# A change to a kernel

A Trainium2 kernel in Tile for eight cores. Each change is traced through the code before it is run; then its result is given, and at the end why.

## The inputs

From the reference program:

~~~python
kernel_name = 'mk_macaron_d1_jaxref_r4_a3cb0b'
~~~

The reference program's inputs, by name, type and shape, before any split over the cores:

~~~text
L0_attn_x: bfloat16 [2, 2048, 256]
L0_attn_Wq: bfloat16 [256, 256]
L0_attn_bq: bfloat16 [256]
L0_attn_Wk: bfloat16 [256, 1024]
L0_attn_bk: bfloat16 [1024]
L0_attn_Wv: bfloat16 [256, 1024]
L0_attn_bv: bfloat16 [1024]
L0_attn_Wo: bfloat16 [1024, 256]
L0_attn_bo: bfloat16 [256]
L0_attn_Wc: bfloat16 [16, 64]
L0_ffn_W_r: bfloat16 [256, 256]
L0_ffn_W_k: bfloat16 [256, 256]
L0_ffn_W_v: bfloat16 [256, 256]
L0_ffn_mu_r: bfloat16 [256]
L0_ffn_mu_k: bfloat16 [256]
~~~

## The kernel

This version passes the check below.

~~~python
import numpy as np
from concourse import bass, mybir
bf16 = mybir.dt.bfloat16
f32 = mybir.dt.float32
AF = mybir.ActivationFunctionType
OP = mybir.AluOpType
ALL = ("core_a", "core_b", "hbm")
G8 = [list(range(8))]
EPS = 1e-5
def input_shard_spec():
    return {
        "L0_attn_x": ("core_a", None, None),
        "L0_attn_Wq": (None, ALL),
        "L0_attn_bq": (ALL,),
        "L0_attn_Wk": (None, ALL),
        "L0_attn_bk": (ALL,),
        "L0_attn_Wv": (None, ALL),
        "L0_attn_bv": (ALL,),
    }
def _select_table():
    t = np.zeros((8, 32, 8), np.float32)
    for c in range(8):
        b, r = divmod(c, 4)
        for i in range(4):
            k = 4 * i + r - 1
            if k >= 0:
                t[c, k, i] = 1.0
                t[c, 8 * (k // 4) + 4 * b + k % 4, 4 + i] = 1.0
    return t
def kernel(tc, ins, outs):
    nc = tc.nc
    x = ins["L0_attn_x"]
    W = {k: ins["L0_ffn_W_" + k] for k in "rkv"}
    table = nc.inline_tensor(_select_table(), name="halo_select")
    from contextlib import ExitStack
    with ExitStack() as es:
        cst = es.enter_context(tc.sbuf_pool(name="cst", bufs=1))
        sm = es.enter_context(tc.sbuf_pool(name="sm", bufs=8))
        wk = es.enter_context(tc.sbuf_pool(name="wk", bufs=4))
        pp = es.enter_context(tc.sbuf_pool(name="pp", bufs=5))
        ps_o = es.enter_context(tc.psum_pool(name="ps_o", bufs=2))
        es_x = es.enter_context(ExitStack())
        ps_x = es_x.enter_context(tc.psum_pool(name="ps_x", bufs=5))
        es.enter_context(tc.manual_schedule(engines={mybir.EngineType.PE}))
        def const(shape, dt, name):
            return cst.tile(shape, dt, name=name)
        wld = {k: const([128, 2, 256], bf16, "wld_" + k) for k in "rkv"}
        xb = const([128, 4, 256], bf16, "xb")
        xh = const([16, 256], bf16, "xh")
        sel32 = const([32, 8], f32, "sel32")
        mu = const([128, 2, 2], bf16, "mu")
        wq = const([128, 2, 32], bf16, "wq")
        wcp = const([128, 128], bf16, "wcp")
        bqp = const([128, 1], bf16, "bqp")
        bk = const([128, 1], bf16, "bk")
        wkk = const([128, 2, 128], bf16, "wkk")
        wv = const([128, 2, 128], bf16, "wv")
        wo = const([128, 8, 256], bf16, "wo")
        bvp = const([128, 128], bf16, "bvp")
        bo = const([1, 256], bf16, "bo")
        one1 = const([1, 128], bf16, "one1")
        xa = [const([128, 8, 256], bf16, f"xa{i}") for i in range(4)]
        yr = [const([128, 8, 128], bf16, f"yr{i}") for i in range(4)]
        og = [const([128, 8, 256], bf16, f"og{i}") for i in range(4)]
        hal = const([32, 256], bf16, "hal")
        qT = [[const([128, 512], bf16, f"qT{b}{i}") for i in range(4)] for b in range(2)]
        kT = [[const([128, 512], bf16, f"kT{b}{i}") for i in range(4)] for b in range(2)]
        V = [[const([128, 4, 2, 65], bf16, f"v{b}{i}") for i in range(4)] for b in range(2)]
        ident = const([128, 128], bf16, "ident")
        mhalf = const([128, 4], f32, "mhalf")
        dummy = const([128, 1], f32, "dummy")
        wz = const([128, 512], bf16, "wz")
        nc.vector.memset(wz[:], 0.0)
        nc.vector.memset(ident[:], 1.0)
        nc.vector.memset(mhalf[:], -0.5)
        for b in range(2):
            for i in (1, 2, 3):
                nc.vector.memset(kT[b][i][:], 0.0)
        nc.scalar.dma_start(out=wld["k"][:], in_=W["k"].rearrange("(a p) c -> p a c", p=128))
        nc.gpsimd.dma_start(out=mu[:, 1, :], in_=ins["L0_ffn_mu_k"].rearrange("(a p) -> p a", p=128))
        nc.gpsimd.dma_start(out=mu[:, 0, :], in_=ins["L0_ffn_mu_r"].rearrange("(a p) -> p a", p=128))
        nc.scalar.dma_start(out=xh[:], in_=x[0].rearrange("(k p) f -> k p f", p=128)[:, 127, :])
        pid = nc.sync.partition_id()
        rr = nc.sync.snap(pid % 4) if hasattr(nc.sync, "snap") else pid % 4
        xv = x[0].rearrange("(i q p) f -> q p i f", i=4, q=4, p=128)
        nc.sync.dma_start(out=xb[:, 0, :], in_=xv[bass.ds(rr, 1), :, 0, :].rearrange("o p f -> (o p) f"))
        nc.sync.dma_start(out=sel32[:], in_=table[bass.ds(pid, 1), :, :].rearrange("o p f -> (o p) f"))
        nc.scalar.dma_start(out=wld["r"][:], in_=W["r"].rearrange("(a p) c -> p a c", p=128))
        nc.sync.dma_start(out=wld["v"][:], in_=W["v"].rearrange("(a p) c -> p a c", p=128))
        nc.sync.dma_start(out=xb[:, 1:4, :], in_=xv[bass.ds(rr, 1), :, 1:4, :].rearrange("o p i f -> (o p) i f"))
        warm_t = ps_x.tile([128, 512], f32, tag="warm", bufs=1, name="warm")
        def warm(n, cols=512, out=None):
            for _ in range(n):
                nc.tensor.matmul((warm_t[:] if out is None else out)[:, 0:cols], lhsT=wz[:, 0:128], rhs=wz[:, 0:cols], start=True, stop=True,
                                 skip_group_check=True)
        warm(8)
        nc.gpsimd.affine_select(out=ident[:], in_=ident[:], pattern=[[-1, 128]], compare_op=OP.is_equal,
                                fill=0.0, base=0, channel_multiplier=1)
        nc.gpsimd.memset(wcp[:], 0.0)
        nc.gpsimd.memset(bqp[:], 0.0)
        wcT = const([128, 144], bf16, "wcT")
        wko = const([128, 2, 144], bf16, "wko")
        nc.gpsimd.memset(wcT[:, 128:144], 0.0)
        nc.gpsimd.memset(wko[:, :, 128:144], 0.0)
        nc.gpsimd.memset(one1[:], 1.0)
        for b in range(2):
            for i in range(4):
                nc.gpsimd.memset(V[b][i][:, :, :, 64:65], 1.0)
        nc.scalar.activation(dummy[:], mhalf[:, 0:1], AF.Exp)
        nc.sync.dma_start(out=wkk[:], in_=ins["L0_attn_Wk"].rearrange("(a p) c -> p a c", p=128))
        nc.sync.dma_start(out=wcp[16:32, 0:64], in_=ins["L0_attn_Wc"][:, :])
        nc.sync.dma_start(out=wcp[80:96, 64:128], in_=ins["L0_attn_Wc"][:, :])
        nc.sync.dma_start(out=wq[:], in_=ins["L0_attn_Wq"].rearrange("(a p) c -> p a c", p=128))
        bq_ = ins["L0_attn_bq"].rearrange("(h p o) -> h p o", h=2, o=1)
        nc.sync.dma_start(out=bqp[0:16, :], in_=bq_[0])
        nc.sync.dma_start(out=bqp[64:80, :], in_=bq_[1])
        nc.sync.dma_start(out=bk[:], in_=ins["L0_attn_bk"].rearrange("(p o) -> p o", o=1))
        nc.sync.dma_start(out=wv[:], in_=ins["L0_attn_Wv"].rearrange("(a p) c -> p a c", p=128))
        nc.sync.dma_start(out=bvp[:], in_=ins["L0_attn_bv"][:].partition_broadcast(128))
        nc.sync.dma_start(out=wo[:], in_=ins["L0_attn_Wo"].rearrange("(a p) c -> p a c", p=128))
        nc.sync.dma_start(out=bo[:], in_=ins["L0_attn_bo"].rearrange("(o f) -> o f", o=1))
        cc = es.enter_context(tc.collective(
            replica_groups=G8, sems=16,
            shared_outs=[t[:] for t in xa + yr + og] + [hal[:]]))
        sems = list(cc.sems)
        def bcast(dst, src, **kw):
            s = sems.pop(0)
            inc = cc.remote_dma_broadcast_einops(dst, src, remote_sem=s, **kw)
            cc.wait_inc(s, inc, acquire=[dst])
        x_open = [True]
        clock = [0.0]
        there = {}
        def arrive(i):
            there[i] = clock[0] + 3.4
        early = [True]
        def psum(shape, dt, name):
            if x_open[0]:
                return ps_x.tile(shape, dt, tag="x", name=name)
            return ps_o.tile(shape, dt, tag="o", name=name)
        def copy_out(dst, src):
            if early[0]:
                nc.scalar.copy(dst, src)
            else:
                nc.vector.tensor_copy(dst, src)
        def ln_stats(src, n):
            st = sm.tile([n, 6], f32, name="st", tag="st")
            nc.vector.bn_stats(st[:], src)
            mv = sm.tile([n, 2], f32, name="mv", tag="mv")
            nc.vector.bn_aggr(mv[:], st[:])
            ve = sm.tile([n, 1], f32, name="ve", tag="ve")
            nc.vector.tensor_scalar(ve[:], mv[:, 1:2], EPS, None, op0=OP.add)
            rs = sm.tile([n, 1], f32, name="rs", tag="rs")
            nc.gpsimd.tensor_tensor(rs[:], ve[:], mhalf[:n, 0:1], op=OP.pow)
            return mv, rs
        def ln_apply(src, dst, st):
            nc.vector.tensor_scalar(dst, src, st[0][:, 0:1], st[1][:], op0=OP.subtract, op1=OP.mult)
        def transposed(src):
            pt = psum([128, 2, 128], bf16, "ptx")
            for ct in range(2):
                nc.tensor.transpose(pt[:, ct, :], src[:, ct * 128:(ct + 1) * 128], ident[:])
            return pt
        wT = {}
        def ffn(xt, resid, out, halo=None):
            pk = psum([128, 2, 128], f32, "pk")
            for s in range(2):
                if s == 1 and halo is not None:
                    halo()
                for jt in range(2):
                    for ct in range(2):
                        nc.tensor.matmul(pk[:, jt, :], lhsT=wT["k"][s][:, ct, jt * 128:(jt + 1) * 128],
                                         rhs=xt[:, ct, 1 - s:129 - s], start=(s == 0 and jt == 0 and ct == 0),
                                         stop=(s == 1 and ct == 1), skip_group_check=True)
            rk = wk.tile([128, 2, 128], bf16, name="rk", tag="rk")
            if early[0]:
                nc.scalar.activation(rk[:], pk[:], AF.Relu)
            else:
                nc.vector.tensor_scalar(rk[:], pk[:], 0.0, None, op0=OP.max)
            if not early[0]:
                yield 0.55, 0
            pr = psum([128, 256], f32, "pr")
            n = 0
            for s in range(2):
                for ct in range(2):
                    nc.tensor.matmul(pr[:], lhsT=xt[:, ct, 1 - s:129 - s], rhs=wT["r"][s][:, ct, :],
                                     start=(n == 0), stop=(n == 3))
                    n += 1
            if early[0]:
                yield 0.8
            k2 = wk.tile([128, 2, 128], bf16, name="k2", tag="k2")
            nc.vector.tensor_tensor(k2[:], rk[:], rk[:], op=OP.mult)
            th = wk.tile([128, 256], f32, name="th", tag="th")
            nc.scalar.activation(th[:], pr[:], AF.Tanh, scale=0.5)
            if not early[0]:
                yield 0.55, 1.0
            pv = psum([128, 256], f32, "pv")
            for jt in range(2):
                nc.tensor.matmul(pv[:], lhsT=k2[:, jt, :], rhs=wT["v"][:, jt, :], start=(jt == 0), stop=(jt == 1))
            if early[0]:
                yield 0.3
            u = wk.tile([128, 256], f32, name="u", tag="u")
            nc.vector.scalar_tensor_tensor(u[:], th[:], 1.0, pv[:], op0=OP.add, op1=OP.mult)
            nc.vector.tensor_tensor(out, u[:], resid, op=OP.add)
        xnh = const([16, 256], bf16, "xnh")
        xt1 = [const([128, 2, 129], bf16, f"xt1_{i}") for i in range(4)]
        x1 = [const([128, 256], f32, f"x1_{i}") for i in range(4)]
        def stage1(i):
            st = ln_stats(xb[:, i, :], 128)
            yield 0
            xn = wk.tile([128, 256], bf16, name="xn", tag="xn")
            ln_apply(xb[:, i, :], xn[:], st)
            pt = transposed(xn)
            if early[0]:
                yield 0.1
            copy_out(xt1[i][:, :, 1:129], pt[:])
            yield 0.1, 0.8
            yield from ffn(xt1[i], xb[:, i, :], x1[i][:])
            st = ln_stats(x1[i][:], 128)
            if early[0]:
                yield 0
            xn2 = wk.tile([128, 256], bf16, name="xn2", tag="xn")
            ln_apply(x1[i][:], xn2[:], st)
            if not early[0]:
                yield 0.3, 3.2, 1.9
            pt = transposed(xn2)
            if early[0]:
                yield 0.1
            xs = wk.tile([128, 2, 128], bf16, name="xs", tag="xs")
            copy_out(xs[:], pt[:])
            bcast(xa[i][:], xs[:].rearrange("p a t -> p (a t)"), repeat="R p f -> S p R f")
            arrive(i)
        sel = const([32, 8], bf16, "sel")
        muf = const([128, 2, 2], f32, "muf")
        omu = const([128, 2, 2], f32, "omu")
        wT["v"] = const([128, 2, 256], bf16, "wvT")
        for k in "kr":
            wT[k] = (const([128, 2, 256], bf16, f"w{k}T1"), const([128, 2, 256], bf16, f"w{k}T2"))
        def weight_t(k):
            pt = ps_x.tile([128, 2, 256], bf16, tag="x", name="pt")
            for ct in range(2):
                for dt_ in range(2):
                    nc.tensor.transpose(pt[:, ct, dt_ * 128:(dt_ + 1) * 128],
                                        wld[k][:, dt_, ct * 128:(ct + 1) * 128], ident[:])
            return pt
        s1 = [stage1(i) for i in range(4)]
        sth = ln_stats(xh[:], 16)
        nc.vector.tensor_copy(muf[:, 1, :], mu[:, 1, :])
        nc.vector.tensor_scalar(omu[:, 1, :], mu[:, 1, :], -1.0, 1.0, op0=OP.mult, op1=OP.add)
        ptk = weight_t("k")
        for s, m_ in ((0, muf), (1, omu)):
            for ct in range(2):
                nc.scalar.activation(wT["k"][s][:, ct, :], ptk[:, ct, :], AF.Copy, scale=m_[:, 1, ct:ct + 1])
        warm(1)
        next(s1[0])
        ln_apply(xh[:], xnh[:], sth)
        nc.vector.tensor_copy(sel[:], sel32[:])
        nc.vector.tensor_copy(muf[:, 0, :], mu[:, 0, :])
        nc.vector.tensor_scalar(omu[:, 0, :], mu[:, 0, :], -1.0, 1.0, op0=OP.mult, op1=OP.add)
        ptr = weight_t("r")
        for ct in range(2):
            nc.scalar.activation(wT["r"][1][:, ct, :], ptr[:, ct, :], AF.Copy, scale=omu[:, 0, ct:ct + 1])
        ph = ps_x.tile([128, 2, 4], f32, tag="x", name="ph")
        for ct in range(2):
            nc.tensor.matmul(ph[:, ct, :], lhsT=xnh[:, ct * 128:(ct + 1) * 128], rhs=sel[0:16, 0:4],
                             start=True, stop=True)
        next(s1[0])
        for i in range(4):
            nc.vector.tensor_copy(xt1[i][:, :, 0:1], ph[:, :, i:i + 1])
        ptv = weight_t("v")
        next(s1[0])
        warm(2, 256)
        nc.vector.tensor_tensor(wT["r"][0][:], ptr[:], muf[:, 0, :].unsqueeze(2).to_broadcast([128, 2, 256]), op=OP.mult)
        nc.scalar.mul(wT["v"][:], ptv[:], 0.25)
        next(s1[1])
        next(s1[0])
        next(s1[0])
        wkT = const([128, 2, 128], bf16, "wkT")
        wcomb = const([128, 2, 128], bf16, "wcomb")
        bcomb = const([128, 1], f32, "bcomb")
        bkc = const([128, 1], f32, "bkc")
        def prep_q():
            pq = psum([128, 3, 128], bf16, "pq")
            for ct in range(2):
                nc.tensor.transpose(pq[:, ct, :], wkk[:, ct, :], ident[:])
            nc.tensor.transpose(pq[:, 2, :], wcp[:], ident[:])
            nc.scalar.copy(wkT[:], pq[:, 0:2, :])
            nc.scalar.copy(wcT[:, 0:128], pq[:, 2, :])
            yield
            pw = psum([128, 2, 128], f32, "pw")
            for ct in range(2):
                nc.tensor.matmul(pw[:, ct, :], lhsT=wkT[:, ct, :], rhs=wcT[:, 0:128], start=True, stop=True)
            nc.scalar.copy(wko[:, :, 0:128], pw[:])
            pb = psum([128, 2], f32, "pb")
            for s_ in range(2):
                nc.tensor.matmul(pb[:, s_:s_ + 1], lhsT=wcT[:, 16 * s_:16 * s_ + 128], rhs=bk[:], start=True, stop=True)
            nc.gpsimd.tensor_copy(wcomb[:], wko[:, :, 0:128])
            nc.gpsimd.tensor_copy(wcomb[:].rearrange("p a (h d) -> p a h d", h=2)[:, :, :, 0:16],
                                  wq[:].rearrange("p a (h d) -> p a h d", h=2))
            nc.scalar.activation(bcomb[:], pb[:, 0:1], AF.Identity, bias=bqp[:])
            nc.scalar.copy(bkc[:], pb[:, 1:2])
        Y = [const([128, 8, 128], bf16, f"Y{i}") for i in range(4)]
        rec = const([128, 2, 8, 4], f32, "rec")
        def project(b, i):
            if not x_open[0]:
                while i not in there:
                    yield 0, 0.5
                if there[i] > clock[0]:
                    yield 0, there[i] - clock[0]
            xv_ = xa[i][:].rearrange("p r (a t) -> p a r t", a=2)
            p_ = psum([128, 512], f32, "pqk")
            for ct in range(2):
                nc.tensor.matmul(p_[:], lhsT=wcomb[:, ct, :], rhs=xv_[:, ct, 4 * b:4 * b + 4, :],
                                 start=(ct == 0), stop=(ct == 1))
            nc.vector.tensor_scalar(qT[b][i][:], p_[:], bcomb[:], None, op0=OP.add)
            if i == 0:
                p_ = psum([128, 512], f32, "pk0")
                for ct in range(2):
                    nc.tensor.matmul(p_[:], lhsT=wko[:, ct, 16:144], rhs=xv_[:, ct, 4 * b:4 * b + 4, :],
                                     start=(ct == 0), stop=(ct == 1))
                nc.scalar.activation(kT[b][i][:], p_[:], AF.Identity, bias=bkc[:])
                yield 1.06, 0
            else:
                for h in range(2):
                    nc.sync.dma_start(out=kT[b][i][64 * h:64 * h + 16, :], in_=qT[b][i][64 * h + 16:64 * h + 32, :])
                yield 0.55, 0, 0.7
            p_ = psum([128, 4, 128], f32, "pvv")
            for q in range(4):
                for ct in range(2):
                    nc.tensor.matmul(p_[:, q, :], lhsT=xv_[:, ct, 4 * b + q, :], rhs=wv[:, ct, :],
                                     start=(ct == 0), stop=(ct == 1))
            nc.vector.tensor_tensor(V[b][i][:, :, :, 0:64], p_[:].rearrange("p q (h l) -> p q h l", h=2),
                                    bvp[:].rearrange("p (h l) -> p h l", h=2).unsqueeze(1).to_broadcast([128, 4, 2, 64]),
                                    op=OP.add)
            yield 0.55, 0, 0.6
        def out_proj(po, yT, kts=range(8)):
            for kt in kts:
                nc.tensor.matmul(po[:], lhsT=yT[:, kt, :], rhs=wo[:, kt, :], start=(kt == 0), stop=False)
            if kts[-1] == 7:
                nc.tensor.matmul(po[:], lhsT=one1[:], rhs=bo[:], start=False, stop=True)
        def finalize(i):
            tail = i == 3
            yT = wk.tile([128, 8, 128], bf16, name="yT", tag="yT")
            if tail:
                pts = [psum([128, 4, 128], bf16, "pty") for _ in range(2)]
                for z in range(2):
                    for kt in range(4):
                        nc.tensor.transpose(pts[z][:, kt, :], yr[i][:, 4 * z + kt, :], ident[:])
                nc.scalar.copy(yT[:, 0:4, :], pts[0][:])
                nc.vector.tensor_copy(yT[:, 4:8, :], pts[1][:])
                warm(3, 256, tail_t)
            else:
                for z in range(2):
                    if z:
                        yield 0.35, 0.3
                    pt = psum([128, 4, 128], bf16, "pty")
                    for kt in range(4):
                        nc.tensor.transpose(pt[:, kt, :], yr[i][:, 4 * z + kt, :], ident[:])
                    nc.vector.tensor_copy(yT[:, 4 * z:4 * z + 4, :], pt[:])
            yield 0.35, 0.9
            po = psum([128, 256], f32, "po")
            if tail:
                out_proj(po, yT)
            else:
                for z in range(3):
                    if z:
                        yield 0.45, 0, 0, True
                    out_proj(po, yT, [(0, 1, 2), (3, 4, 5), (6, 7)][z])
            x2 = wk.tile([128, 256], f32, name="x2", tag="x2")
            nc.vector.tensor_tensor(x2[:], po[:], x1[i][:], op=OP.add)
            st = ln_stats(x2[:], 128)
            xn3 = wk.tile([128, 256], bf16, name="xn3", tag="xn3")
            ln_apply(x2[:], xn3[:], st)
            if tail:
                warm(10, 256, tail_t)
            bcast(hal[8 * i:8 * i + 8, :], xn3[127:128, :], repeat="R p f -> S (R p) f")
            yield 0.45, 3.4, 1.7
            pt = transposed(xn3)
            xt = wk.tile([128, 2, 129], bf16, name="xt3", tag="xt3")
            copy_out(xt[:, :, 1:129], pt[:])
            if tail:
                warm(2, 256, tail_t)
            yield 0.2, 1.5
            def halo():
                ph = psum([128, 2, 1], f32, "ph3")
                n = 8 * (i + 1)
                for ct in range(2):
                    nc.tensor.matmul(ph[:, ct, :], lhsT=hal[0:n, ct * 128:(ct + 1) * 128],
                                     rhs=sel[0:n, 4 + i:5 + i], start=True, stop=True)
                nc.vector.tensor_copy(xt[:, :, 0:1], ph[:])
            ob = wk.tile([128, 256], bf16, name="ob", tag="ob")
            if not tail:
                halo()
                yield 0.05, 0.6
            yield from ffn(xt, x2[:], ob[:], halo=halo if tail else None)
            bcast(og[i][:], ob[:], repeat="R p f -> S p R f")
            for b in range(2):
                (nc.scalar if tail and b else nc.sync).dma_start(out=outs[0][b, 512 * i:512 * i + 512, :].rearrange("(r p) f -> p r f", p=128),
                                  in_=og[i][:, 4 * b:4 * b + 4, :])
        steps = [(b, g, p) for i in range(4) for b in range(2) for g in (2 * i, 2 * i + 1)
                 for p in [g] + list(range(g))]
        S_t, P_t, acc_t = {}, {}, {}
        def qk(t):
            b, g, p = steps[t]
            S = S_t[t] = ps_s.tile([128, 2, 512], f32, tag="S", name="S")
            for kt in range(2):
                d = 128 if (p == g and kt == 1) else 0
                ki, kq = divmod(2 * p + kt, 4)
                for h in range(2):
                    hs = slice(64 * h, 64 * h + 64)
                    nc.tensor.matmul(S[:, h, 256 * kt:256 * kt + 256 - d],
                                     lhsT=kT[b][ki][hs, kq * 128:(kq + 1) * 128],
                                     rhs=qT[b][g // 2][hs, 256 * (g % 2) + d:256 * (g % 2) + 256],
                                     start=True, stop=True)
        def softexp(t):
            b, g, p = steps[t]
            S = S_t.pop(t)
            P = P_t[t] = pp.tile([128, 2, 512], bf16, tag="P", name="P")
            n = 384 if p == g else 512
            nc.scalar.activation(P[:, :, 0:n], S[:, :, 0:n], AF.Exp, scale=0.125)
            if p == g:
                for kt in range(2):
                    nc.gpsimd.affine_select(out=P[:, :, 256 * kt:256 * kt + 128], in_=P[:, :, 256 * kt:256 * kt + 128],
                                            pattern=[[0, 2], [1, 128]], compare_op=OP.is_ge, fill=0.0,
                                            base=0, channel_multiplier=-1)
        units = [(b, g) for i in range(4) for b in range(2) for g in (2 * i, 2 * i + 1)]
        whole = set(units[:4] + units[-1:])
        def av(t):
            b, g, p = steps[t]
            P = P_t.pop(t)
            first, last = p == g, p == (g - 1 if g else 0)
            full = (b, g) in whole
            if first:
                z0 = units.index((b, g)) % 2
                acc_t[(b, g)] = [ps_a.tile([128, 2, 2, 65], f32, tag=f"acc{z}", name=f"acc{z}")
                                 for z in ([z0] if full else [0, 1])]
            acc = acc_t[(b, g)]
            for kt in range(2):
                ki, kq = divmod(2 * p + kt, 4)
                for h in range(2):
                    for qb in range(2):
                        if first and kt == 1 and qb == 0:
                            continue
                        col = 256 * kt + 128 * qb - (128 if first and kt == 1 else 0)
                        for z in range(len(acc)):
                            zs = slice(0, 128) if full else slice(64 * z, 64 * z + 64)
                            nc.tensor.matmul(acc[z][:, h, qb, :], lhsT=P[zs, h, col:col + 128],
                                             rhs=V[b][ki][zs, kq, h, :],
                                             start=(first and kt == 0 and h == 0 and qb == 0),
                                             stop=(last and kt == 1), skip_group_check=True)
            if last:
                if full:
                    u = acc[0]
                else:
                    lo = wk.tile([128, 2, 2, 65], f32, name="lo", tag="lo")
                    nc.vector.tensor_copy(lo[:], acc[0][:])
                    u = wk.tile([128, 2, 2, 65], f32, name="su", tag="su")
                    nc.vector.tensor_tensor(u[:], lo[:], acc[1][:], op=OP.add)
                rc = rec[:, b, g, :].rearrange("p (h q) -> p h q", h=2)
                nc.vector.reciprocal(rc, u[:, :, :, 64])
                i = g // 2
                s0 = 4 * b + 2 * (g % 2)
                nc.vector.tensor_tensor(
                    Y[i][:, s0:s0 + 2, :].rearrange("p q (h l) -> p h q l", h=2), u[:, :, :, 0:64],
                    rc.unsqueeze(3).to_broadcast([128, 2, 2, 64]), op=OP.mult)
        def hop(task):
            for c in task:
                return c
            return None
        def drain(task):
            for _ in task:
                pass
        pq_ = prep_q()
        hop(pq_)
        hop(s1[1])
        hop(s1[1])
        hop(s1[0])
        drain(pq_)
        hop(s1[1])
        hop(s1[2])
        hop(s1[0])
        hop(s1[0])
        hop(s1[1])
        hop(s1[1])
        hop(s1[2])
        hop(s1[2])
        hop(s1[2])
        warm(4, 256)
        proj = {(b, i): project(b, i) for i in range(4) for b in range(2)}
        hop(proj[(0, 0)])
        hop(s1[2])
        hop(s1[1])
        hop(s1[1])
        hop(s1[2])
        hop(s1[3])
        warm(3, 256)
        es_x.close()
        x_open[0] = False
        ps_s = es.enter_context(tc.psum_pool(name="ps_s", bufs=2))
        ps_a = es.enter_context(tc.psum_pool(name="ps_a", bufs=1))
        qk(0)
        softexp(0)
        class Task:
            def __init__(self, gen, due, ready=0.0):
                self.gen, self.due, self.ready = gen, due, ready
        first_step = {}
        for t, (b, g, p) in enumerate(steps):
            first_step.setdefault((b, g // 2), t)
        tasks = [Task(proj[(b, i)], first_step[(b, i)] - 5) for i in range(1, 4) for b in range(2)]
        tasks += [Task(s1[i], first_step[(0, i)] - 10) for i in (2, 3)]
        tasks.sort(key=lambda k: k.due)
        act_end = [0.0, 0.0]
        sends, starts = {}, {}
        def run(task):
            c = hop(task.gen)
            if c is None:
                tasks.remove(task)
                return
            cost, wait, dve, hold = c + (0, 0.5, False)[len(c) - 1:] if isinstance(c, tuple) else (c, 0, 0.5, False)
            alone[0] = task if hold else None
            clock[0] += cost
            vec[0] = max(vec[0], clock[0]) + dve
            task.ready = clock[0] + wait
        def background(t):
            switch = 0.22
            while True:
                for task in [alone[0]] if alone[0] else tasks:
                    if task.ready <= clock[0] and (clock[0] < act_end[1] and vec[0] < clock[0] + 0.7 or task.due - t < 8 and clock[0] < act_end[1] + 0.3):
                        clock[0] += switch
                        switch = 0.0
                        run(task)
                        break
                else:
                    return
        held = []
        vec = [0.0]
        alone = [None]
        for t in range(len(steps)):
            b, g, p = steps[t]
            if t + 1 < len(steps):
                b1, g1, p1 = steps[t + 1]
                if p1 == g1 and g1 % 2 == 0:
                    while alone[0]:
                        run(alone[0])
                    drain(s1[g1 // 2])
                    drain(proj[(b1, g1 // 2)])
                clock[0] = max(clock[0], act_end[0])
                qk(t + 1)
                clock[0] += 0.33
            if t:
                softexp(t)
            if t == 0:
                hop(proj[(0, 0)])
                hop(proj[(1, 0)])
                clock[0] += 1.6
            if t == 1:
                clock[0] -= 0.4
            if t == 2:
                hop(proj[(1, 0)])
                early[0] = False
                hop(s1[2])
                hop(s1[3])
                clock[0] += 1.2
            act_end = [act_end[1], max(act_end[1], clock[0] - 0.33) + (0.69 if p == g else 0.91)]
            for i in sends.pop(t, ()):
                bcast(yr[i][:], Y[i][:], rearrange="R p S f -> S p R f")
                tasks.append(Task(finalize(i), 1000 + i, clock[0] + 2.6))
            if t:
                hold = steps[t - 1][1] == steps[t - 1][2] and steps[t - 1][:2] not in whole
                if hold and t > 1:
                    background(t)
                for a_ in held + ([] if hold else [t - 1]):
                    clock[0] = max(clock[0], act_end[0] + 0.2)
                    av(a_)
                    clock[0] += 0.27
                    ub, ug, up = steps[a_]
                    if up == max(ug - 1, 0):
                        vec[0] = max(vec[0], clock[0]) + (0.45 if (ub, ug) in whole else 1.1)
                held = [t - 1] if hold else []
                bb, gg, pp_ = steps[t - 1]
                if bb == 1 and gg % 2 == 1 and pp_ == gg - 1 and gg < 7:
                    sends[t + 2] = [gg // 2]
                if not hold and t > 1:
                    background(t)
        av(len(steps) - 1)
        bcast(yr[3][:], Y[3][:], rearrange="R p S f -> S p R f")
        tasks.sort(key=lambda k: k.due)
        for task in tasks:
            drain(task.gen)
        tail_t = ps_s.tile([128, 2, 512], f32, tag="S", name="tail_t")[:, 0, :]
        warm(10, 256, tail_t)
        early_tail = True
        drain(finalize(3))
~~~

## The check

Each version is built for the chip and then run in the instruction-level simulator with its race detector on. The run must end, and the outputs must be finite and agree with the reference within bounds. A version can fail by a data race, a semaphore race, a deadlock, NaN or inf, wrong values, a read of memory that it has not written, or a refusal by the build. The simulator fills memory that was never written with NaN and refuses most reads of bytes that still belong to an earlier tile. Tile gives a tile its slot at its first write; tiles of one tag take their slots in the order in which the code first writes them, while other ready work may be reordered; a deadlock over slots is found when the kernel is built. The race detector takes semaphore waits and drains, with what follows from them, as order. Queue order serves between TensorE's matmuls and transposes, except in the row-tile case below; on another engine it does not order a compute instruction's write after an earlier compute instruction's read, whatever the distance. It also counts as data races, when nothing orders them, two engines on one PSUM bank and 32-partition quadrant, reads included; two matmuls from different row tiles of one tiling mode into one bank and quadrant; and two Pool instructions in which different Q7 cores both read or both write the same 16 partitions, the cores being counted from each operand's start partition. A wait on an engine's compute instruction covers its earlier compute instructions. Most reads of SBUF or PSUM bytes last written under another tensor's name are refused, padding included.

## Change 1, to the kernel above

~~~diff
--- before.py
+++ after.py
@@ -15,7 +15,6 @@
         "L0_attn_Wk": (None, ALL),
         "L0_attn_bk": (ALL,),
         "L0_attn_Wv": (None, ALL),
-        "L0_attn_bv": (ALL,),
     }
 def _select_table():
     t = np.zeros((8, 32, 8), np.float32)
@@ -56,8 +55,9 @@
         wkk = const([128, 2, 128], bf16, "wkk")
         wv = const([128, 2, 128], bf16, "wv")
         wo = const([128, 8, 256], bf16, "wo")
-        bvp = const([128, 128], bf16, "bvp")
+        bvc = const([128, 8], bf16, "bvc")
         bo = const([1, 256], bf16, "bo")
+        bo2 = const([1, 256], bf16, "bo2")
         one1 = const([1, 128], bf16, "one1")
         xa = [const([128, 8, 256], bf16, f"xa{i}") for i in range(4)]
         yr = [const([128, 8, 128], bf16, f"yr{i}") for i in range(4)]
@@ -116,7 +116,7 @@
         nc.sync.dma_start(out=bqp[64:80, :], in_=bq_[1])
         nc.sync.dma_start(out=bk[:], in_=ins["L0_attn_bk"].rearrange("(p o) -> p o", o=1))
         nc.sync.dma_start(out=wv[:], in_=ins["L0_attn_Wv"].rearrange("(a p) c -> p a c", p=128))
-        nc.sync.dma_start(out=bvp[:], in_=ins["L0_attn_bv"][:].partition_broadcast(128))
+        nc.sync.dma_start(out=bvc[:], in_=ins["L0_attn_bv"].rearrange("(a p) -> p a", p=128))
         nc.sync.dma_start(out=wo[:], in_=ins["L0_attn_Wo"].rearrange("(a p) c -> p a c", p=128))
         nc.sync.dma_start(out=bo[:], in_=ins["L0_attn_bo"].rearrange("(o f) -> o f", o=1))
         cc = es.enter_context(tc.collective(
@@ -319,23 +319,32 @@
                 nc.scalar.activation(kT[b][i][:], p_[:], AF.Identity, bias=bkc[:])
                 yield 1.06, 0
             else:
-                for h in range(2):
-                    nc.sync.dma_start(out=kT[b][i][64 * h:64 * h + 16, :], in_=qT[b][i][64 * h + 16:64 * h + 32, :])
+                nc.sync.dma_start(out=kT[b][i][:].rearrange("(h p) f -> h p f", h=2)[:, 0:16, :],
+                                  in_=qT[b][i][:].rearrange("(h p) f -> h p f", h=2)[:, 16:32, :])
                 yield 0.55, 0, 0.7
             p_ = psum([128, 4, 128], f32, "pvv")
             for q in range(4):
                 for ct in range(2):
                     nc.tensor.matmul(p_[:, q, :], lhsT=xv_[:, ct, 4 * b + q, :], rhs=wv[:, ct, :],
                                      start=(ct == 0), stop=(ct == 1))
-            nc.vector.tensor_tensor(V[b][i][:, :, :, 0:64], p_[:].rearrange("p q (h l) -> p q h l", h=2),
-                                    bvp[:].rearrange("p (h l) -> p h l", h=2).unsqueeze(1).to_broadcast([128, 4, 2, 64]),
-                                    op=OP.add)
+            (nc.scalar.copy if i == 0 else nc.vector.tensor_copy)(
+                V[b][i][:, :, :, 0:64], p_[:].rearrange("p q (h l) -> p q h l", h=2))
             yield 0.55, 0, 0.6
+        def fold_bv():
+            pb = psum([1, 256], f32, "pbo")
+            for kt in range(8):
+                nc.tensor.matmul(pb[:], lhsT=bvc[:, kt:kt + 1], rhs=wo[:, kt, :], start=(kt == 0), stop=(kt == 7))
+            bof = const([1, 256], f32, "bof")
+            nc.vector.tensor_tensor(bof[:], pb[:], bo[:], op=OP.add)
+            nc.gpsimd.tensor_copy(bo[:], bof[:])
+            nc.gpsimd.tensor_tensor(bo2[:], bof[:], bo[:], op=OP.subtract)
+            yield 1.1, 0
         def out_proj(po, yT, kts=range(8)):
             for kt in kts:
                 nc.tensor.matmul(po[:], lhsT=yT[:, kt, :], rhs=wo[:, kt, :], start=(kt == 0), stop=False)
             if kts[-1] == 7:
-                nc.tensor.matmul(po[:], lhsT=one1[:], rhs=bo[:], start=False, stop=True)
+                nc.tensor.matmul(po[:], lhsT=one1[:], rhs=bo[:], start=False, stop=False)
+                nc.tensor.matmul(po[:], lhsT=one1[:], rhs=bo2[:], start=False, stop=True)
         def finalize(i):
             tail = i == 3
             yT = wk.tile([128, 8, 128], bf16, name="yT", tag="yT")
@@ -505,7 +514,7 @@
         for t, (b, g, p) in enumerate(steps):
             first_step.setdefault((b, g // 2), t)
         tasks = [Task(proj[(b, i)], first_step[(b, i)] - 5) for i in range(1, 4) for b in range(2)]
-        tasks += [Task(s1[i], first_step[(0, i)] - 10) for i in (2, 3)]
+        tasks += [Task(s1[2], -100), Task(s1[3], first_step[(0, 3)] - 10), Task(fold_bv(), 40)]
         tasks.sort(key=lambda k: k.due)
         act_end = [0.0, 0.0]
         sends, starts = {}, {}
@@ -551,14 +560,6 @@
                 hop(proj[(0, 0)])
                 hop(proj[(1, 0)])
                 clock[0] += 1.6
-            if t == 1:
-                clock[0] -= 0.4
-            if t == 2:
-                hop(proj[(1, 0)])
-                early[0] = False
-                hop(s1[2])
-                hop(s1[3])
-                clock[0] += 1.2
             act_end = [act_end[1], max(act_end[1], clock[0] - 0.33) + (0.69 if p == g else 0.91)]
             for i in sends.pop(t, ()):
                 bcast(yr[i][:], Y[i][:], rearrange="R p S f -> S p R f")
@@ -575,6 +576,14 @@
                     if up == max(ug - 1, 0):
                         vec[0] = max(vec[0], clock[0]) + (0.45 if (ub, ug) in whole else 1.1)
                 held = [t - 1] if hold else []
+                if t == 1:
+                    hop(proj[(1, 0)])
+                    clock[0] += 0.55
+                if t == 2:
+                    hop(s1[2])
+                    hop(s1[3])
+                    early[0] = False
+                    clock[0] += 0.5
                 bb, gg, pp_ = steps[t - 1]
                 if bb == 1 and gg % 2 == 1 and pp_ == gg - 1 and gg < 7:
                     sends[t + 2] = [gg // 2]
~~~

### Trace

1. The diff, hunk by hunk.
 - `input_shard_spec` drops `L0_attn_bv`, so each core receives the whole vector.
 - Consts: `bvp` [128,128] bf16 goes; `bvc` [128,8] bf16 and `bo2` [1,256] bf16 come.
 - The `bvp` broadcast load becomes a strided `bvc` load.
 - `project`: two kT DMAs become one with a three-dim SBUF pattern on each side; the V add becomes a plain copy, on ScalarE for i=0.
 - `fold_bv` is new: a PSUM tile of tag "o", a const `bof`, rewrites of `bo` and `bo2`.
 - `out_proj` gains a matmul with `bo2`.
 - Tasks: s1[2] has due -100, and `fold_bv` has due 40.
 - The t==1 and t==2 blocks move after `av`, and `early[0] = False` now follows two hops.

2. Bias algebra. `bvc[:]` from `"(a p) -> p a"` with p=128 and 1024 elements gives bvc[p,a] = bv[128a+p]. `wo` uses the same `"(a p) c -> p a c"`, and yT's `kt` is the rank block of `yr`. V without bias, divided by the sum from the ones column, yields attention minus bv, because the weights add to 1. So bv·Wo + bo is the right constant. The sum is split into bf16 `bo` plus remainder `bo2`, keeping precision.

3. Operands of `fold_bv`. lhsT [128,1] and rhs [128,256] give pb [1,256], 1024 bytes, inside a bank. `tensor_tensor(bof[:], pb[:], bo[:])` has one PSUM input, which VectorE allows. The Pool instructions touch SBUF only, all starting at partition 0, so the same Q7 core owns them. `bo` is overwritten after `bof` exists, and `bof` needs the VectorE read of `bo`, so the write follows that read by data dependency. SBUF grows by under 2 KiB; no total is needed.

4. Could `out_proj` be traced before `fold_bv` writes `bo2`? The task list is sorted once, and finalize tasks are appended afterwards, so fold precedes them in the list. Fold has ready 0. A finalize with due 1000+i passes only the first clause of the condition, which fold, examined earlier with the same clock and vec, passes as well. `alone[0]` is set only by a finalize that has already begun. After the loop, the sort by due puts 40 before 1000. So `bo2` is always written first, through `for task in [alone[0]] if alone[0] else tasks`.

5. V copy for i=0. Source `"p q (h l) -> p q h l"` has shape [128,4,2,64], equal to the destination slice. ScalarE may read PSUM and write bf16 to SBUF. Column 64 is written by the Pool memset and untouched here. No new overlap.

6. The moved hops. Steps run (0,0,0), (0,1,1), (0,1,0), (1,0,0). proj(1,0) writes qT/kT at t=0 and V at t=1. At t=2, `drain(proj[(b1, g1 // 2)])` exhausts it before qk(3). Nothing is read early.

7. Slots after the `early` move. s1[2] has had six hops and stands after the second `ln_stats`; s1[3] has had one. At t=2 with `early` still true, s1[2] runs `transposed(xn2)` and stops at `yield 0.1`; s1[3] runs `transposed(xn)` and stops at its own. Two pt tiles therefore hold both slots of ps_o (bufs=2). Can the PE order then lock? A following matmul on tag "o" waits for the s1[2] pt, whose reader is `copy_out(xs[:], pt[:])`. With `early` now false that is a VectorE copy, which depends only on transposes already issued. The same holds for `copy_out(xt1[i][:, :, 1:129], pt[:])`. Neither needs a later PE instruction, and VectorE is not under the manual schedule, so the slots come free.

8. Sends. There are still sixteen `bcast` calls (xa, yr, hal, og, four each) for `sems=16`, and the Python schedule is identical on every core. The order of pops may shift, but equally everywhere. `drain(s1[g1 // 2])` precedes `drain(proj[...])`, so `there[i]` is set before the while loop could spin.

9. The merged K copy: `kT[b][i][:].rearrange("(h p) f -> h p f", h=2)[:, 0:16, :]` from the same view of qT sliced `[:, 16:32, :]`. Each tensor is [128,512] bf16, one row being 512 elements (1024 bytes). The destination pattern is [64 rows, 2], [1 row, 16], [1, 512]. Dim 0 steps 64 partitions; dim 1 steps one whole partition and is not the leading dim. Is that a legal way to name partitions 0-15 and 64-79? The Trainium skill's DMA page states that an SBUF-side pattern whose non-leading dim steps whole partitions builds and runs but mis-addresses: the partition comes from dim 0 only, and later steps move inside that partition's row. The old code looped over h with slices `64 * h:64 * h + 16`, whose partition dim was dim 0.

10. Applying the rule to proj(0,1), the first with i != 0. The source starts at partitions 16 and 80; for k=0 it covers its row, bytes 0-1023. For k=1 it starts at byte 1024, past the end of qT's row, and k=15 ends at byte 16384. So 15 of 16 runs read whatever lies after qT01 in that partition, under other names or never written. The destination likewise covers 16 KiB from kT01 in partitions 0 and 64, over neighbouring tiles that Tile does not associate with this access. Partitions 1-15 and 65-79 keep the zeros of the memset. No shape register walks the destination in the printed lines, so that exemption is not shown.

11. Weighing. The algebra, slots, task order and semaphores close. The K copy does not: by the stated addressing it leaves its tensors on every schedule, at the first projection with i>=1. The read past qT's row would be met first, as an out-of-bounds or foreign-tile access; wrong scores would be the later symptom. The skill says the form builds, which speaks against a refusal. The remaining doubt is whether the simulator resolves the pattern flatly, in which case the copy equals the old two and the kernel would probably pass. The forecast is a read outside the tile.

Verdict before the run: it reads memory that it has not written, or goes out of bounds (chance of passing: 40 in 100).

### Result

The version read memory that it had not written, or went out of bounds.

~~~text
concourse.bass_interp.WorkerFailure: Worker process crashed during simulation: 2 (exit code 1), 4 (exit code 1), 7 (exit code 1)
Worker 2 raised ValueError: qT01_146: access pattern [[32768, 2], [1, 8192]] at element offset 8192, with 2-byte elements, spans bytes [0, 16384) of each partition, counted from the tensor's first byte there, but the tensor's bytes there are [0, 1024). On trn2 a run past the end does not wrap into the next partition: it lands on whatever is allocated after the tensor in the same one. Keep the access inside the tensor, or allocate one tensor that covers the whole range
(The other workers' errors are in this exception's `raised`, and on stderr.)
~~~

## Trying a fix

Steps 9 and 10 found this: offset 8192 in `qT01_146` is row 16, [32768, 2] steps 64 rows, and [1, 8192] is 16 rows flattened, hence 16384 bytes against 1024. Each h needs its own DMA with partitions in dim 0; no other printed SBUF pattern repeats the slip.

~~~diff
--- before.py
+++ after.py
@@ -320,6 +320,6 @@
                 yield 1.06, 0
             else:
-                nc.sync.dma_start(out=kT[b][i][:].rearrange("(h p) f -> h p f", h=2)[:, 0:16, :],
-                                  in_=qT[b][i][:].rearrange("(h p) f -> h p f", h=2)[:, 16:32, :])
+                for h in range(2):
+                    nc.sync.dma_start(out=kT[b][i][64 * h:64 * h + 16, :], in_=qT[b][i][64 * h + 16:64 * h + 32, :])
                 yield 0.55, 0, 0.7
             p_ = psum([128, 4, 128], f32, "pvv")
~~~

Each DMA now names 16 partitions in dim 0 and one 1024-byte row, so source and destination stay inside qT and kT. No space is added; six projections gain one DMA each, as in the passing kernel. The remaining risk is a fault hidden behind the first, in `fold_bv`, in the moved hops or in the two `ps_o` slots held across the `early` switch. The slot and task orders appear to close, so passing is likely. Chance of passing: 86 in 100.

The patched version passed the check.

The run confirms that the K copy was the only fault the check met: the bias fold and moved hops pass unchanged. The patched version was not run on a chip. The patch cures the fault and gives up the merged K copy, restoring two DMAs per projection for `i` from 1 to 3. "Each h needs its own DMA" is a little too strong: the rule asks only that dim 0 alone step the partitions, though no single dim 0 step names just these two blocks of 16.

## Why change 1 failed

The rule, from the Trainium skill's DMA page: an SBUF operand takes its partition from dim 0 alone. Before the change, the slices `64 * h:64 * h + 16` and the loop over `h` kept the partitions in dim 0, with `h` outside the pattern.

A chip would be harmed: the page says such a pattern builds, runs and mis-addresses, on the destination side as well (not run).

The trace in hindsight. Steps 9 and 10 decided it. Step 6 is false where it says "proj(1,0) writes qT/kT at t=0 and V at t=1". `arrive(0)` ran with the clock at 0, so `there[0]` is 3.4 against a clock of 0.33. The t=0 hop therefore stops at `yield 0, there[i] - clock[0]`, the t=1 hop writes qT/kT, and the drain at t=2 writes V. That still precedes qk(3), so the step's closure holds. The result settles step 11's doubt: the simulator does not resolve the pattern flatly.

To carry over. When two DMAs on partition slices are merged through a rearranged SBUF view, check that only dim 0 steps partitions.
